# A change to a kernel

A Trainium2 kernel in raw Bass. Each change is traced through the code before it is run; then its result is given, and at the end why.

## The inputs

From the reference program:

~~~python
kernel_name = 'mk_flamingo_gated_d2_seqx_r4_da77c8'
~~~

The reference program's inputs, by name, type and shape:

~~~text
x: float32 [4, 512, 512]
fside_BxS2xS2_0: float32 [4, 512, 512]
ctx_1024: float32 [4, 512, 256]
fside_BxSx2_0: float32 [4, 512, 2]
g_xattn: float32 [2]
g_ffn: float32 [2]
L0_ffn_gate_w: float32 [8, 512]
L0_ffn_gate_b: float32 [8]
L0_ffn_W1: float32 [8, 256, 512]
L0_ffn_W2: float32 [8, 512, 256]
L0_ffn_W3: float32 [8, 256, 512]
L0_ffn_Ws1: float32 [256, 512]
L0_ffn_Ws2: float32 [512, 256]
L0_ffn_Ws3: float32 [256, 512]
L1_xattn_Wq: float32 [512, 512]
L1_xattn_Wkv: float32 [256, 1024]
L1_xattn_Wout: float32 [512, 512]
L1_xattn_bout: float32 [512]
L1_ffn_router_w: float32 [8, 512]
L1_ffn_w1: float32 [8, 512, 128]
L1_ffn_w2: float32 [8, 128, 512]
L1_ffn_w3: float32 [8, 512, 128]
~~~

## The kernel

This version passes the check below. Parts that the changes do not touch are left out, as marked.

~~~python
import math
from contextlib import ExitStack, contextmanager
import numpy as np
import concourse.bass as bass
from concourse import mybir
P = 128
F32 = mybir.dt.float32
BF16 = mybir.dt.bfloat16
F16 = mybir.dt.float16
I32 = mybir.dt.int32
U32 = mybir.dt.uint32
ALU = mybir.AluOpType
# ... lines 13 to 17 left out
ROUNDER = 12582912.0
# ... lines 19 to 22 left out
    def __init__(self, eng, sem, base=0):
        self.eng, self.sem, self.base, self.n = eng, sem, base, 0
    def step(self, ins):
        ins.then_inc(self.sem, 1)
        self.n += 1
    def wait(self):
        self.eng.wait_ge(self.sem, self.base + self.n)
# ... lines 30 to 32 left out
    def sem(name):
        held.append(nc.alloc_semaphore(f"{prefix}{name}"))
        return held[-1]
# ... lines 36 to 49 left out
def flamingo_gated_stack(nc, x, fside_sq, ctx, fside_pos, g_xattn, g_ffn, gate_w, gate_b, W1, W2, W3,
                         Ws1, Ws2, Ws3, Wq, Wkv, Wout, bout, router_w, w1, w2, w3, out):
    NB, S, D = x.shape
    TB = S // P
    NT = NB * TB
    DC = D // P
    with ExitStack() as top:
        X = top.enter_context(nc.sbuf_tensor("X", [P, NT, D], F32))
        identf = top.enter_context(nc.sbuf_tensor("identf", [P, P], F32))
        identb = top.enter_context(nc.sbuf_tensor("identb", [P, P], BF16))
        tg = top.enter_context(nc.sbuf_tensor("tg", [P, 4], F32))
        ln_eps = top.enter_context(nc.sbuf_tensor("ln_eps", [P, 1], F32))
        PS = top.enter_context(nc.psum_tensor("PS", [P, 8, 512], F32))
        tables = nc.dram_tensor("rope_tables", (NB, P, 2, S), F32).ap()
        k_raw = nc.dram_tensor("k_raw", (NB * DC, P, S), F32).ap()
        k_parts = nc.dram_tensor("k_parts", (NB, 3, D, S), BF16).ap()
# ... lines 66 to 83 stand in the diff
    IC = I0 // P
    with ExitStack() as s:
        def sb(name, shape, dt=F32):
            return s.enter_context(nc.sbuf_tensor(name, shape, dt))
        sem = s.enter_context(signals(nc, "l0_"))
        class Linear:
            def __init__(self, n, k, xin, win):
# ... lines 91 to 95 left out
                self.root = sb(f"root{n}", [P, self.kc])
# ... lines 97 to 125 left out
        xh = sb("xh", [P, TB, D])
        guw = sb("guw", [P, 4, D])
        dw = sb("dw", [P, 4, I0])
        stats = sb("stats", [P, NB * TB, 6])
        mv = sb("mv", [P, NB * TB, 2])
        sd = sb("sd", [P, NB * TB])
        rstd = sb("rstd", [P, NB * TB])
# ... lines 133 to 140 left out
        up = Linear("_up", D, xh, guw)
# ... lines 142 to 146 left out
        side = SideJobs(nc, sb, sem, PS, identf, ctx, fside_pos, Wkv, tables_dram, k_raw, v_dram)
# ... lines 148 to 152 left out
        var_ready = sem("var_ready")
        sd_ready = sem("sd_ready")
        shift_ready = sem("shift_ready")
        hs_ready = sem("hs_ready")
        silu_ready = sem("silu_ready")
# ... lines 158 to 163 stand in the diff
        block = s.enter_context(nc.Block())
        @block.sync
        def _(sp):
# ... lines 167 to 170 left out
            sp.dma_start(gates[:, 0:2], g_xattn.partition_broadcast(P)).then_inc(gates_loaded, 16)
            sp.dma_start(gates[:, 2:4], g_ffn.partition_broadcast(P)).then_inc(gates_loaded, 16)
            sp.dma_start(X[:, TB:, :], x_v[:, TB:, :]).then_inc(x_loaded[1], 16)
            for i in range(NB + 1):
                side.sync_store(sp, i, 0)
                if i < NB - 1:
                    sp.wait_ge(up.scales_ready, i + 1)
                    sp.dma_start(guw[:], fside_v[i + 1]).then_inc(up.w_loaded, 16)
                if 1 <= i < NB:
# ... lines 180 to 186 stand in the diff
            pool.memset(identb[:], 0.0).then_inc(consts_ready, 1)
            pool.memset(ln_eps[:], LN_EPS).then_inc(consts_ready, 1)
            pool.wait_ge(consts_ready, 3)
            for m in (identf, identb):
                pool.affine_select(out=m[:], in_=m[:], compare_op=ALU.not_equal, fill=1.0, base=0,
                                   pattern=[[-1, P]], channel_multiplier=1).then_inc(consts_ready, 1)
            pool.memset(before[:], 1.0).then_inc(counting_ready, 1)
            pool.memset(ones_b[:], 1.0).then_inc(counting_ready, 1)
            pool.wait_ge(counting_ready, 2)
            pool.affine_select(out=before[:], in_=before[:], compare_op=ALU.is_gt, fill=0.0, base=0,
                               pattern=[[1, P]], channel_multiplier=-1).then_inc(counting_ready, 1)
            side.pool_start(pool)
            def add_batch(b):
                for t in range(TB):
                    pool.wait_ge(y_ready, b * TB + t + 1)
                    rows = X[:, b * TB + t, :]
                    nc.gpsimd.tensor_tensor(rows, y[:, t, :], rows, ALU.add).then_inc(x_updated, 1)
# ... lines 204 to 338 left out
        def _(act):
            def root(L, b):
                act.wait_ge(L.ratio_ready, b + 1)
                nc.scalar.activation(L.root[:], L.ratio[:], ACT.Sqrt).then_inc(L.root_ready, 1)
# ... lines 343 to 357 left out
            def take_up_w(u, half, bank):
                act.wait_ge(up.wqT_done, 2 * u + half + 1)
                nc.scalar.activation(up.wqT[:, 2 * half:2 * half + 2, :], PS[:, bank:bank + 2, :], ACT.Copy,
                                     bias=-ROUNDER).then_inc(up.wqT_ready, 1)
            def take_down_w(d):
                act.wait_ge(down.wqT_done, d + 1)
                nc.scalar.activation(down.wqT[:], PS[:, 4:6, :], ACT.Copy, bias=-ROUNDER).then_inc(down.wqT_ready, 1)
            def take_down_x(d):
                act.wait_ge(down.xqT_done, d + 1)
                nc.scalar.activation(down.xqT[:], PS[:, 4:7:2, :], ACT.Copy, bias=-ROUNDER).then_inc(down.xqT_ready, 1)
            def norm_root(b):
                tiles = slice(b * TB, (b + 1) * TB)
                act.wait_ge(var_ready, b + 1)
                nc.scalar.activation(sd[:, tiles], mv[:, tiles, 1], ACT.Sqrt, bias=ln_eps[:]).then_inc(sd_ready, 1)
# ... lines 372 to 376 left out
            def normalize(b):
                act.wait_ge(shift_ready, b)
                act.wait_ge(up.x_scaled, b)
                for t in range(b * TB, (b + 1) * TB):
                    last = nc.scalar.activation(xh[:, t % TB, :], X[:, t, :], ACT.Identity, bias=row_shift[:, t % TB:t % TB + 1],
                                                scale=rstd[:, t:t + 1])
                last.then_inc(up.x_ready, 1)
            def bring_root():
                nc.scalar.activation(spare_root[:], ln_eps[:], ACT.Sqrt)
            norm_root(0)
            side.scalar_start(act)
            for i in range(NB):
# ... lines 389 to 396 left out
                root(up, u)
# ... lines 398 to 402 left out
                if d >= 0:
                    root(down, d)
# ... lines 405 to 419 left out
                if u == 0:
                    act.wait_ge(gates_loaded, 32)
                    nc.scalar.activation(tg[:], gates[:], ACT.Tanh).then_inc(tg_ready, 1)
# ... lines 423 to 434 left out
            root(down, d)
# ... lines 436 to 438 left out
            shift_w(down, d)
            take_wsc_row(down, d, 4)
# ... lines 441 to 446 stand in the diff
            side.scalar(act, NB, 6)
        @block.vector
        def _(v):
            ch = Chain(v, steps)
            def row_stats(b):
                tiles = range(b * TB, (b + 1) * TB)
                for t in tiles:
                    ch.step(nc.vector.bn_stats(stats[:, t, :], X[:, t, :]))
                ch.wait()
                for t in tiles:
                    last = nc.vector.bn_aggr(mv[:, t, :], stats[:, t, :])
                last.then_inc(var_ready, 1)
            def row_scales(b):
                tiles = slice(b * TB, (b + 1) * TB)
                v.wait_ge(sd_ready, b + 1)
                ch.step(nc.vector.reciprocal(rstd[:, tiles], sd[:, tiles]))
                ch.wait()
            def row_shifts(b):
                row_scales(b)
                tiles = slice(b * TB, (b + 1) * TB)
                nc.vector.scalar_tensor_tensor(row_shift[:], mv[:, tiles, 0], -1.0, rstd[:, tiles], ALU.mult, ALU.mult).then_inc(shift_ready, 1)
            def normalize(b):
                row_scales(b)
                for t in range(b * TB, (b + 1) * TB):
                    last = nc.vector.tensor_scalar(xh[:, t % TB, :], X[:, t, :], mv[:, t, 0:1], rstd[:, t:t + 1],
                                                   ALU.subtract, ALU.mult)
# ... lines 473 to 481 left out
            def ratio(L, b):
# ... lines 483 to 485 left out
                ch.step(nc.vector.reciprocal(L.inv_w[:], L.amax[:, L.kc:]))
                ch.wait()
                nc.vector.tensor_tensor(L.ratio[:], L.amax[:, 0:L.kc], L.inv_w[:], ALU.mult).then_inc(L.ratio_ready, 1)
            def s_columns(L, b):
                v.wait_ge(L.root_ready, b + 1)
                ch.step(nc.vector.tensor_scalar(L.s_col[:], L.root[:], QUANT_EPS, None, ALU.max))
                ch.wait()
                nc.vector.reciprocal(L.rs_col[:], L.s_col[:]).then_inc(L.s_cols_ready, 1)
# ... lines 494 to 496 left out
            def w_scales(L, b):
# ... lines 498 to 502 left out
                nc.vector.reciprocal(L.inv_scale[:, 4:8], L.scale[:, 4:8]).then_inc(L.scales_ready, 1)
# ... lines 504 to 506 left out
            def x_scales(L, b):
# ... lines 508 to 512 left out
                nc.vector.reciprocal(L.inv_scale[:, 0:4], L.scale[:, 0:4]).then_inc(L.x_scaled, 1)
            def take_up_x(b):
                for half, bank in ((0, 2), (1, 0)):
                    v.wait_ge(up.xqT_done, 2 * b + half + 1)
                    nc.vector.tensor_scalar(up.xqT[:, 2 * half:2 * half + 2, :], PS[:, bank:bank + 2, :], ROUNDER, None,
                                            ALU.subtract).then_inc(up.xqT_ready, 1)
# ... lines 519 to 528 left out
            def gate_scale(b):
                ch.step(nc.vector.tensor_scalar(gated_scale[:], down.scale[:, 0:4], tg[:, 0:1], None, ALU.mult))
                ch.wait()
            def take_down(b, tiles):
                v.wait_ge(down.wsc_row_ready, b + 1)
                if b:
                    v.wait_ge(x_updated, b * TB)
# ... lines 536 to 539 left out
            def add_rows(b, t):
                v.wait_ge(y_ready, b * TB + t + 1)
                rows = X[:, b * TB + t, :]
                nc.vector.tensor_tensor(rows, y[:, t, :], rows, ALU.add).then_inc(x_updated, 1)
# ... lines 544 to 605 left out
            v.wait_ge(down.x_ready, NB * TB)
            scale_w(down, d, 6, 256)
            w_scales(down, d)
# ... lines 609 to 620 stand in the diff
        self.IC = inner // P
        self.NT = tokens // P
        self.tiles = 2 * self.NT + experts - 1
UNROLL = 4
FIRST = 2
class Weights:
    FILLS, RING = 6, 4
    def __init__(self, nc, sb, sem, PS, identf, W13, W2, shared13, shared2, W1_d, W2_d, W3_d, Ws1, Ws2, Ws3):
        self.nc, self.PS, self.identf, self.W13, self.W2 = nc, PS, identf, W13, W2
        self.shared13, self.shared2 = shared13, shared2
        self.E, self.I, self.D = W1_d.shape
# ... lines 632 to 638 left out
        self.sources = [(Ws1.rearrange(rows, p=P), Ws3.rearrange(rows, p=P), Ws2.rearrange(rows, p=P))]
# ... lines 640 to 663 left out
    def scalar(self, act, f):
# ... lines 665 to 667 left out
        else:
            out = self.W13[:, n - 1, part, :] if part < self.DC else self.W2[:, n - 1, part - self.DC, :]
        act.wait_ge(self.filled, f + 1)
        self.nc.scalar.copy(out, self.PS[:, f % self.RING, :]).then_inc(self.taken, 1)
def shared_weights(keep, inner, d):
# ... lines 673 to 679 stand in the diff
    assert NB == 4
    TURNS = (2, 0, 3, 1)
    BUFFER = (0, 1, 0, 0)
    LATE = (2, 3)
    NS = moe.NT // 2
    with ExitStack() as s:
# ... lines 686 to 705 stand in the diff
        rwT_ready = sem("rwT_ready")
        pick_ready = sem("pick_ready")
        var_ready = sem("var_ready")
        sd_ready = sem("sd_ready")
        xh_ready = sem("xh_ready")
        x_turned = sem("x_turned")
        xT_ready = sem("xT_ready")
        xT_stored = sem("xT_stored")
        lT_done = sem("lT_done")
        lT_ready = sem("lT_ready")
        l_turned = sem("l_turned")
        logits_ready = sem("logits_ready")
        xn_stored = sem("xn_stored")
        first_idx_ready, first_gathered = sem("first_idx_ready"), sem("first_gathered")
        steps = sem("norm_steps")
        xn_v = xn_dram.rearrange("(b t p) d -> b p t d", p=P, t=TB)
        router = Router(nc, sb, sem, PS[:, 4, :], moe, before, ones_b, logits, gate_b_row, True, weights, pos,
                        tile_set, token_of, xh[:].rearrange("p t d -> p (t d)").bitcast(F16))
        shared13, shared2 = shared_weights(shared_w, I, D)
        turned = Weights(nc, sb, sem, PS, identf, W13, W2, shared13, shared2, *raw)
# ... lines 726 to 738 left out
        def front(first_set, turn, logit, up, down, set_of, choose, count, place):
# ... lines 740 to 769 left out
            rows(3, (2, 3), last_logits, nothing)
            hidden(4, 1, 0, nothing, count)
            hidden(5, 1, 1, nothing, nothing)
# ... lines 773 to 784 stand in the diff
        @block.vector
        def _(v):
            ch = Chain(v, steps)
            def norm(n):
                b = TURNS[n]
                for t in range(TB):
                    ch.step(nc.vector.bn_stats(stats[:, t, :], X[:, b * TB + t, :]))
                ch.wait()
# ... lines 793 to 802 stand in the diff
                    last = nc.vector.tensor_scalar(xh[:, t, :], X[:, b * TB + t, :],
                                                   mv[:, t, 0:1], rstd[:, t:t + 1], ALU.subtract, ALU.mult)
                last.then_inc(xh_ready, 1)
            def add(j):
                v.wait_ge(z_ready, j + 1)
                nc.vector.tensor_tensor(X[:, j, :], X[:, j, :], Z[j % ZR][:], ALU.add).then_inc(added, 1)
            for c in range(DC):
                if c == 0:
                    last = nc.vector.tensor_copy(pick[:], identf[:, 0:E])
                else:
# ... lines 813 to 821 stand in the diff
            v.wait_ge(gb_loaded, 16)
            v.wait_ge(x_turned, NB * DC)
            v.wait_ge(xn_stored, NB * 16)
            router.vector(v, lambda: add(2))
            for j in range(3, NS):
                add(j)
            router.vector_end(v)
        @block.scalar
        def _(act):
            act.wait_ge(rw_turned, 1)
# ... lines 832 to 845 stand in the diff
                        act.wait_ge(lT_done, (1, 3)[n - 2])
                        act.wait_ge(xT_stored, 16 * (n - 1))
                    nc.scalar.copy(xT[BUFFER[n]][:, c, :], PS[:, c, :]).then_inc(xT_ready, 1)
                if n < NB - 1:
                    root(n + 1)
                if TURNS[n] in LATE:
                    act.wait_ge(xT_ready, (n + 1) * DC)
                    act.dma_start(xT_late[TURNS[n] - LATE[0]], xT[BUFFER[n]][:]).then_inc(xT_stored, 16)
# ... lines 854 to 856 left out
                nc.scalar.copy(lT[:], PS[:, 4, :]).then_inc(lT_ready, 1)
            def logit(n):
                b = TURNS[n]
# ... lines 860 to 862 left out
            def take_z(j):
# ... lines 864 to 866 left out
                nc.scalar.activation(Z[j % ZR][:], PS[:, 7, :], ACT.Copy, scale=tgate).then_inc(z_ready, 1)
# ... lines 868 to 875 left out
            front(first_set, turn, logit, take_hidden, take_z, lambda f: turned.scalar(act, f),
                  lambda: router.scalar(act, True), lambda: None, lambda: router.scalar_place(act))
# ... lines 878 to 885 stand in the diff
                    pool.wait_ge(down_done, b * TB)
                nc.gpsimd.tensor_tensor(HT[:, i, :], SG[:], UP[:], ALU.mult).then_inc(HT_ready, 1)
# ... lines 888 to 892 left out
            store(2)
            gate(0, 1)
            store(3)
            gate(1, 0)
            gate(1, 1)
            pool.wait_ge(xn_stored, 16 * NB)
            pool.wait_ge(router.token_of_ready, 1)
            rows, idx = first_rows
            for k in range(FIRST):
                pool.tensor_copy(idx[:, k:k + 1], token_of[:, k:k + 1]).then_inc(first_idx_ready, 1)
                pool.wait_ge(first_idx_ready, k + 1)
                pool.nop(nofuse=True)
                pool.indirect_dma_start(out=rows[k][:], out_offset=None, in_=xn_dram,
                                        in_offset=bass.IndirectOffsetOnAxis(ap=idx[:, k:k + 1].bitcast(U32), axis=0)).then_inc(first_gathered, 16)
# ... lines 907 to 913 stand in the diff
            pe.wait_ge(rwT_ready, 1)
            def first_set():
# ... lines 916 to 928 stand in the diff
                for c in range(DC):
                    pe.wait_ge(xT_ready, n * DC + c + 1)
                    last = nc.tensor.matmul(PS[32 * c:32 * c + 32, 4, :], rwT[:, c, :], xT[BUFFER[n]][:, c, :], start=True, stop=True)
                last.then_inc(lT_done, 1)
            def logit(n):
                pe.wait_ge(lT_ready, n + 1)
                pe.wait_ge(pick_ready, DC)
                for t in range(TB):
                    last = nc.tensor.matmul(PS[:, 4, t * E:(t + 1) * E], lT[:, t * P:(t + 1) * P], pick[:], start=True, stop=True)
# ... lines 938 to 957 left out
class Router:
    def __init__(self, nc, sb, sem, bank, moe, before, ones_b, logits, gate_b_row, softmax_first, weights, pos,
                 tile_set, token_of, onehot):
        self.nc, self.bank, self.moe, self.before, self.ones_b, self.logits = nc, bank, moe, before, ones_b, logits
        self.gate_b_row, self.softmax_first, self.weights, self.pos = gate_b_row, softmax_first, weights, pos
        self.tile_set, self.token_of = tile_set, token_of
        E, NT, R = moe.E, moe.NT, moe.tiles
# ... lines 965 to 1021 left out
        last = [(k, t) for k in range(2) for t in range(self.moe.NT)][-1]
# ... lines 1023 to 1027 left out
    def scalar_place(self, act):
        act.wait_ge(self.placed, 1)
        self.nc.scalar.copy(self.token_of[:], self.bank[:, 0:self.moe.tiles]).then_inc(self.token_of_ready, 1)
# ... lines 1031 to 1038 left out
    def tensor(self, pe):
# ... lines 1040 to 1043 left out
        self.nc.tensor.matmul(self.bank[:, n:2 * n], self.ones_b[:], m, start=True, stop=True).then_inc(self.ranks_done, 1)
    def vector(self, v, meanwhile):
        nc, E, NT, R = self.nc, self.moe.E, self.moe.NT, self.moe.tiles
        ch = Chain(v, self.steps)
# ... lines 1048 to 1058 left out
        if self.softmax_first:
            do(nc.vector.tensor_reduce(self.top[:, 0, :], self.logits[:], AX.X, ALU.max))
            nc.vector.tensor_tensor(self.rank[:], self.logits[:], over_e(self.top[:, 0, :]), ALU.subtract).then_inc(self.shifted, 1)
# ... lines 1062 to 1080 left out
        else:
            v.wait_ge(self.mask_ready, 1)
            nc.vector.tensor_tensor(self.first[:], self.top[:, 1, :], self.top[:, 0, :], ALU.subtract).then_inc(self.shifted, 1)
# ... lines 1084 to 1120 left out
        nc.vector.tensor_copy(self.pos[:], self.posf[:]).then_inc(self.slots_ready, 1)
# ... lines 1122 to 1127 left out
class KeyRotation:
    LAG = 1
    STEPS = 7
    def __init__(self, nc, sb, sem, k_raw, tables_dram, k_parts):
        self.nc, self.k_raw, self.tables_dram, self.k_parts = nc, k_raw, tables_dram, k_parts
        self.NB, _, _, self.S = tables_dram.shape
# ... lines 1134 to 1136 left out
        self.raw = [sb(f"k_raw{k}", [P, 1, self.S]) for k in range(2)]
# ... lines 1138 to 1151 left out
    def sync_start(self, sp):
        sp.dma_start(self.tab[:], self.tables_dram.rearrange("b p k s -> p b k s")).then_inc(self.tab_loaded, 16)
    def sync(self, sp, group, turn):
# ... lines 1155 to 1157 left out
        if unit:
# ... lines 1159 to 1161 left out
            sp.dma_start(self.raw[k][:, 0, :], self.k_raw[bass.ds(m, 1)].rearrange("a p s -> p (a s)")).then_inc(self.raw_loaded[k], 16)
# ... lines 1163 to 1171 left out
    def vector(self, v, group, turn):
# ... lines 1173 to 1177 left out
        raw, swapped, parts = self.raw[k][:], self.swapped[:], self.parts[k]
        ch = Chain(v, self.steps, m * self.STEPS)
# ... lines 1180 to 1190 left out
        else:
# ... lines 1192 to 1201 left out
            nv.tensor_tensor(parts[:, 2:3, :], raw, parts[:, 1:2, :], ALU.subtract).then_inc(self.cut, 1)
def expert_tiles(nc, PS, ident, moe, W13, W2, tile_set, token_of, xn_dram, y_dram, keys, first_rows):
    I, IC, T, dt = moe.I, moe.IC, moe.tiles, moe.dt
    D = xn_dram.shape[1]
    DC = D // P
    U = UNROLL
    with ExitStack() as s:
        def sb(name, shape, dt=F32):
            return s.enter_context(nc.sbuf_tensor(f"{moe.name}_{name}", shape, dt))
        sem = s.enter_context(signals(nc, f"{moe.name}_"))
        idx = sb("idx", [P, U], I32)
        G = first_rows + [sb(f"G{k}", [P, D], dt) for k in range(FIRST, U)]
# ... lines 1214 to 1234 left out
        def pipelined(eng, stages, beside=None):
            deepest = max(lag for _, lag in stages)
            G = 2 * U
# ... lines 1238 to 1259 left out
        def _(pool):
            def gather(j, k):
# ... lines 1262 to 1267 left out
                pool.tensor_copy(idx[:, k:k + 1], token_of[:, bass.ds(j, 1)]).then_inc(idx_ready, 1)
# ... lines 1269 to 1361 left out
class Combine:
    def __init__(self, nc, sb, sem, X, dt, weights, pos, tgate, y_dram, ring, homes=()):
        self.nc, self.X, self.weights, self.pos, self.tgate, self.y_dram, self.ring = nc, X, weights, pos, tgate, y_dram, ring
        self.NT, D = X.shape[1], X.shape[2]
# ... lines 1366 to 1372 left out
    def pool(self, pool, t):
# ... lines 1374 to 1376 left out
        for k in range(2):
            pool.indirect_dma_start(out=self.rows[r][k], out_offset=None, in_=self.y_dram,
                                    in_offset=bass.IndirectOffsetOnAxis(ap=self.pos[:, k, t:t + 1].bitcast(U32), axis=0),
                                    ).then_inc(self.fetched[r], 16)
    def vector_start(self, v):
        self.nc.vector.tensor_scalar(self.tw[:], self.weights[:], self.tgate, None, ALU.mult).then_inc(self.tw_ready, 1)
# ... lines 1383 to 1385 left out
        ch = Chain(v, self.steps, t)
# ... lines 1387 to 1390 left out
def combine_and_store(nc, X, moe, weights, pos, tgate, y_dram, out):
    NT = moe.NT
    with ExitStack() as s:
        def sb(name, shape, dt=F32):
            return s.enter_context(nc.sbuf_tensor(f"{moe.name}c_{name}", shape, dt))
        sem = s.enter_context(signals(nc, f"{moe.name}c_"))
        rows = Combine(nc, sb, sem, X, moe.dt, weights, pos, tgate, y_dram, 4)
# ... lines 1398 to 1413 left out
            for t in range(NT):
                rows.vector(v, t)
# ... lines 1416 to 1422 stand in the diff
    with ExitStack() as s:
        def sb(name, shape, dt=F32):
            return s.enter_context(nc.sbuf_tensor(f"f0_{name}", shape, dt))
        W13 = sb("W13", [P, E, D // P, 2 * I])
        W2T = sb("W2", [P, E, moe.IC, D])
        tile_set = sb("tile_set", [P, moe.tiles], I32)
        token_of = sb("token_of", [P, moe.tiles], I32)
        first_rows = [sb(f"G{k}", [P, D]) for k in range(FIRST)]
# ... lines 1431 to 1437 stand in the diff
    SECOND = {0: 6, 4: 3}
    KINDS = [("x", 0), ("x", 1)] + [("k", n) for n in range(4)] + [("v", n) for n in range(4)]
# ... lines 1440 to 1443 left out
    def __init__(self, nc, sb, sem, PS, identf, ctx, fside_pos, Wkv, tables_dram, k_raw, v_dram):
        self.nc, self.PS, self.bank, self.identf = nc, PS, PS[:, self.BANK, :], identf
        self.fside_pos, self.Wkv, self.tables_dram, self.k_raw, self.v_dram = fside_pos, Wkv, tables_dram, k_raw, v_dram
        self.NB, self.S, C = ctx.shape
        self.NPOS = fside_pos.shape[2]
        self.CC, self.TB, self.D = C // P, self.S // P, Wkv.shape[1] // 2
        self.DC, self.NH = self.D // P, self.D // HEAD
        S = self.S
        assert self.CC == 2 and self.DC == 4 and self.TB == 4
        self.ctx_v = ctx.rearrange("b (t p) c -> b p t c", p=P)
        self.wkv = sb("wkv", [P, self.CC, 2 * self.D])
        self.cin = sb("cin", [P, self.TB, C])
        self.pos = sb("pos", [self.NPOS, S])
# ... lines 1457 to 1504 left out
    def sync_start(self, sp):
        sp.dma_start(self.cin[:], self.ctx_v[0]).then_inc(self.ctx_loaded, 16)
        sp.dma_start(self.pos[:], self.fside_pos[0].rearrange("s p -> p s"), allow_slow_non_contiguous=True).then_inc(self.pos_loaded, 16)
        sp.dma_start(self.wkv[:], self.Wkv.rearrange("(c p) n -> p c n", p=P)).then_inc(self.wkv_loaded, 16)
    def sync_store(self, sp, i, half):
        for b, kind, n in [job for slot in (self.schedule[i][:4], self.schedule[i][4:])[half] for job in slot]:
# ... lines 1511 to 1513 left out
            if kind == "r" and b < self.NB - 1:
                sp.wait_ge(self.made, self.count(b, kind, n))
                sp.dma_start(self.pos[:], self.fside_pos[b + 1].rearrange("s p -> p s"), allow_slow_non_contiguous=True).then_inc(self.pos_loaded, 16)
            if kind == "k":
                sp.wait_ge(self.taken, self.count(b, kind, n))
                sp.dma_start(self.k_raw[b * self.DC + n], self.kf[:, n, :]).then_inc(self.k_stored, 16)
            if kind == "v":
                sp.wait_ge(self.taken, self.count(b, kind, n))
                sp.dma_start(self.v_dram[b, :, :, n, :].rearrange("c p n -> p c n"),
# ... lines 1523 to 1611 left out
        ch = Chain(pool, self.steps_wave, b * self.WAVES)
# ... lines 1613 to 1634 left out
    def pool_tables(self, pool, b):
# ... lines 1636 to 1641 left out
        pool.dma_start(self.tables_dram[b], self.tab[:]).then_inc(self.tab_stored, 16)
    def pool_end(self, pool):
        pool.wait_ge(self.tab_stored, 16 * self.NB)
def rotate_and_cut(eng, ch, src, swapped, turned, tab, n, parts, ready):
# ... lines 1646 to 1660 left out
    eng.tensor_tensor(parts[2], turned, parts[1], ALU.subtract).then_inc(ready, 1)
class LateTiles:
    DOWN = (6, 0, 1, 6, 6, 6, 6, 6)
    def __init__(self, nc, sem, X, PS, identf, late, work, homes):
        keep, self.xT_dram, self.tgate = late
        self.nc, self.X, self.PS, self.identf, self.homes = nc, X, PS, identf, homes
# ... lines 1667 to 1669 left out
        self.I = I = 2 * P
        self.IC = I // P
        self.W13, self.W2 = shared_weights(keep, I, X.shape[2])
# ... lines 1673 to 1689 left out
        last = self.nc.tensor.matmul(self.bank(n), self.homes[k][:, c, t * P:(t + 1) * P], self.W13[:, c, :], start=(c == 0), stop=(c == self.DC - 1))
# ... lines 1691 to 1718 left out
        last = self.nc.tensor.matmul(self.PS[:, self.DOWN[n], :], self.HT[n % 2][:, c * P:(c + 1) * P], self.W2[:, c, :],
                                     start=(c == 0), stop=(c == self.IC - 1))
        if c == self.IC - 1:
            last.then_inc(self.down_done, 1)
    def add(self, v, n):
        v.wait_ge(self.down_done, n + 1)
        x = self.X[:, self.first + n, :]
        self.nc.vector.scalar_tensor_tensor(x, self.PS[:, self.DOWN[n], :], self.tgate, x, ALU.mult, ALU.add).then_inc(self.added, 1)
class LastStage:
    def __init__(self, nc, sem, X, PS, identf, identb, tg, ln_eps, ffn, early, xT, Q6, K6, tab, qf, swapped, parts):
        router_w, w1, w2, w3, out = ffn
        self.nc, self.X, self.PS, self.identf, self.identb, self.ln_eps = nc, X, PS, identf, identb, ln_eps
        self.router_w, self.w1, self.w2, self.w3 = router_w, w1, w2, w3
        self.E, self.D, self.I = E, D, I = w1.shape
        self.NT, self.DC, self.TB = NT, DC, TB = X.shape[1], D // P, 4
        self.NB, self.HE = NT // TB, E // 2
        HE = self.HE
        assert HE * I == 512 and DC == 4 and E * DC == 32
        self.tgate = tg[:, 3:4]
        self.SIDE = PS[:, 7, :]
        self.W13 = early[:].rearrange("p a c d -> p (a c d)").bitcast(BF16).rearrange("p (c m e i) -> p c m e i", c=DC, m=2, e=E)
        self.W2T = K6[0][:].rearrange("p o h s -> p (o h s)").rearrange("p (e d) -> p e d", e=E)
        self.xT = xT
        self.xb = [Q6[0][:, k].rearrange("p h s -> p (h s)").rearrange("p (c n) -> p c n", c=DC) for k in range(2)]
        self.xh = [Z[:].rearrange("p o h s -> p (o h s)").bitcast(F32).rearrange("p (t d) -> p t d", t=TB) for Z in (Q6[1], K6[1])]
# ... lines 1744 to 1750 left out
        self.lT = qf[:, 0, :]
# ... lines 1752 to 1765 left out
        self.rw = parts[:].rearrange("p i s -> p (i s)").bitcast(F32)[0:E, 0:D]
# ... lines 1767 to 1769 left out
        self.stats = piece([NT, 6])
        self.mv = piece([NT, 2])
        self.sd = piece([NT])
        self.rstd = piece([NT])
# ... lines 1774 to 1778 left out
        self.rw_loaded, self.w13_loaded, self.w2_loaded = f1("rw_loaded"), [f1(f"w13_loaded{h}") for h in range(2)], f1("w2_loaded")
        self.consts_ready, self.rw_turned, self.rwT_ready = f1("consts_ready"), f1("rw_turned"), f1("rwT_ready")
        self.pick_ready = f1("pick_ready")
        self.steps_norm, self.var_ready, self.sd_ready, self.xh_ready = f1("steps_norm"), f1("var_ready"), f1("sd_ready"), f1("xh_ready")
# ... lines 1783 to 1794 left out
    def sync(self, sp):
        sp.dma_start(self.rw, self.router_w).then_inc(self.rw_loaded, 16)
# ... lines 1797 to 1800 left out
    def pool_load_up(self, pool, h):
        for e in range(h * self.HE, (h + 1) * self.HE):
            for m, w in enumerate((self.w1, self.w3)):
                pool.dma_start(self.W13[:, :, m, e, :], w[e].rearrange("(c p) i -> p c i", p=P)).then_inc(self.w13_loaded[h], 16)
    def pool_load_down(self, pool):
        pool.dma_start(self.W2T, self.w2.rearrange("e i d -> i e d")).then_inc(self.w2_loaded, 16)
# ... lines 1807 to 1821 left out
    def pool_main(self, pool):
        TB, HE, I = self.TB, self.HE, self.I
# ... lines 1824 to 1847 left out
    def tile_statistics(self, t):
        self.nc.vector.bn_stats(self.stats[:, t, :], self.X[:, t, :]).then_inc(self.steps_norm, 1)
    def aggregates(self, v, b, n=1):
# ... lines 1851 to 1853 left out
        last.then_inc(self.var_ready, n)
# ... lines 1855 to 1858 left out
    def row_roots(self, v, b, n=2):
        v.wait_ge(self.sd_ready, b + n)
        self.nc.vector.reciprocal(self.rstd[:, self.tiles(b, n)], self.sd[:, self.tiles(b, n)]).then_inc(self.roots_ready, 1)
        v.wait_ge(self.roots_ready, 1 if b < 2 else b)
    def normalize(self, v, b):
# ... lines 1864 to 1868 left out
        last.then_inc(self.xh_ready, 1)
    RANK, GATE = 5, 3
    def choose_rank(self, v, b):
        nc, TB, E = self.nc, self.TB, self.E
# ... lines 1873 to 1883 left out
        nc.vector.tensor_tensor(self.shifted, self.logits, self.top.unsqueeze(2).to_broadcast([P, TB, E]), ALU.subtract).then_inc(self.shifted_ready, 1)
# ... lines 1885 to 1893 left out
        nc, TB, E = self.nc, self.TB, self.E
# ... lines 1895 to 1906 left out
    def vector_main(self, v):
        nc, PS, TB, NB, NT = self.nc, self.PS, self.TB, self.NB, self.NT
# ... lines 1909 to 1915 left out
        def add(j):
            v.wait_ge(self.y_done, j + 1)
            nc.vector.scalar_tensor_tensor(self.X[:, j, :], PS[:, 5 + j % 2, :], self.tgate, self.X[:, j, :], ALU.mult, ALU.add).then_inc(self.x_added, 1)
# ... lines 1919 to 1932 left out
    def root(self, act, b, n=2):
        act.wait_ge(self.var_ready, b + n)
        self.nc.scalar.activation(self.sd[:, self.tiles(b, n)], self.mv[:, self.tiles(b, n), 1], ACT.Sqrt, bias=self.ln_eps[:]).then_inc(self.sd_ready, n)
# ... lines 1936 to 1948 left out
    def take_router(self, act, b):
# ... lines 1950 to 1952 left out
        self.nc.scalar.copy(self.lT, self.SIDE).then_inc(self.lT_ready, 1)
    def scalar_main(self, act):
        nc, PS, TB, NB, NT = self.nc, self.PS, self.TB, self.NB, self.NT
# ... lines 1956 to 1985 left out
    def turn_x(self, pe, b, c):
        nc = self.nc
        if (b, c) == (0, 0):
            pe.wait_ge(self.rw_loaded, 16)
# ... lines 1990 to 1993 left out
        if c == 0:
            pe.wait_ge(self.xh_ready, b + 1)
# ... lines 1996 to 2015 left out
        nc, PS, TB, DC, E, HE, NT = self.nc, self.PS, self.TB, self.DC, self.E, self.HE, self.NT
# ... lines 2017 to 2073 left out
def attention(nc, X, PS, identf, identb, ones_b, tg, ln_eps, tgate, Wq, Wout, bout, tables_dram, k_parts, v_dram, routed,
              late_work, ffn):
    NT, D = X.shape[1], X.shape[2]
    NB, TB, DC, S = NT // 4, 4, D // P, 512
# ... lines 2078 to 2091 left out
    with ExitStack() as s:
        def sb(name, shape, dt=F32):
            return s.enter_context(nc.sbuf_tensor(f"a_{name}", shape, dt))
        sem = s.enter_context(signals(nc, "a_"))
        early = sb("early", [P, 2, DC, D])
        wq, xh = early[:, 0], early[:, 1]
# ... lines 2098 to 2104 left out
        E = [keep[:, 0:4 * S].rearrange("p (h s) -> p h s", s=S), sb("E1", [P, 4, S])]
        xT = sb("xT", [P, DC, S])
        stats = sb("stats", [P, TB, 6])
        mv = sb("mv", [P, TB, 2])
        sd = sb("sd", [P, TB])
        rstd = sb("rstd", [P, TB])
# ... lines 2111 to 2121 left out
        weights, pos, ys, ffn_gate = routed
        rows = Combine(nc, sb, sem, X, F32, weights, pos, ffn_gate, ys, 4, [attnT[1][:, d, :] for d in range(DC)])
# ... lines 2124 to 2132 left out
        var_ready, sd_ready, xh_ready, bias_added = sem("var_ready"), sem("sd_ready"), sem("xh_ready"), sem("bias_added")
# ... lines 2134 to 2157 left out
        f1 = LastStage(nc, sem, X, PS, identf, identb, tg, ln_eps, ffn, early, xT, Q6, K6, tab[0], qf, swapped, parts)
# ... lines 2159 to 2162 left out
        def before(b, c, n):
# ... lines 2164 to 2267 left out
        def _(sp):
# ... lines 2269 to 2271 left out
            def load_kv(unit):
# ... lines 2273 to 2280 left out
                sp.dma_start(V[k][:].rearrange("p t h d -> p (t h d)"), v_dram[bass.ds(unit[0], 1), k].rearrange("a p t n -> p (a t n)")).then_inc(kv_loaded[k], 16)
            def turn(b, c):
# ... lines 2283 to 2286 left out
                if unit[1] == 0:
# ... lines 2288 to 2292 left out
                    sp.dma_start(tab[0][:], tables_dram[bass.ds(unit[0], 1)].rearrange("a p k s -> p (a k) s")).then_inc(tab_loaded, 16)
# ... lines 2294 to 2361 left out
        def _(pe):
            B = PS[:, 7, :]
            def do(kind, unit, extra):
# ... lines 2365 to 2371 left out
                if kind == "x":
                    pe.wait_ge(xh_ready, b + 1)
# ... lines 2374 to 2507 left out
        def _(act):
# ... lines 2509 to 2528 left out
            def turn(b, c):
# ... lines 2530 to 2583 left out
                def root(nb):
                    act.wait_ge(var_ready, nb + 1)
                    nc.scalar.activation(sd[:], mv[:, :, 1], ACT.Sqrt, bias=ln_eps[:]).then_inc(sd_ready, 1)
# ... lines 2587 to 2615 left out
        def _(v):
# ... lines 2617 to 2631 left out
            last.then_inc(var_ready, 1)
            v.wait_ge(sd_ready, 1)
# ... lines 2634 to 2637 left out
            last.then_inc(xh_ready, 1)
# ... lines 2639 to 2643 left out
            def turn(b, c):
# ... lines 2645 to 2650 left out
                if measured:
                    chs = Chain(v, steps_norm, measured * NORM)
                    first, collect = MEASURE_AT.get(measured, (0, 4))
                    for t in range(TB):
                        def stat(t=t):
                            v.wait_ge(rows.tile_added, measured * TB + t + 1)
                            if t == 0:
                                v.wait_ge(sd_ready, measured)
                            chs.step(nc.vector.bn_stats(stats[:, t, :], X[:, bass.ds(measured * TB + t, 1), :].rearrange("p a d -> p (a d)")))
                        at(first + t, stat)
                    def aggregate():
# ... lines 2662 to 2665 left out
                        last.then_inc(var_ready, 1)
                    at(collect, aggregate)
                nb = batch_to_norm(b, c)
                if nb is not None:
                    chn = Chain(v, steps_norm, nb * NORM + TB)
                    def normalize(tiles):
                        if tiles[0] == 0:
                            v.wait_ge(sd_ready, nb + 1)
# ... lines 2674 to 2680 left out
                        if tiles[-1] == TB - 1:
                            last.then_inc(xh_ready, 1)
                    def add_bias(tiles):
                        if nb == 0:
                            v.wait_ge(tbias_loaded, 16)
                            nc.vector.tensor_scalar(tbias[:], tbias[:], tgate, None, ALU.mult).then_inc(tbias_ready, 1)
                            v.wait_ge(tbias_ready, 1)
                        if tiles[0] == 0:
                            v.wait_ge(xh_ready, nb + 1)
# ... lines 2690 to 2712 left out
                if is_unit(*m):
                    chm = Chain(v, steps_max, (n_unit(m) - 1) * MAXCUT)
                    def cut_max():
# ... lines 2716 to 2726 left out
                        nc.vector.tensor_tensor(mcut[:, :, 2, :], ntop[:], mcut[:, :, 1, :], ALU.subtract).then_inc(mcut_ready, 1)
# ... lines 2728 to 2753 left out
                if (b, c) == (NB - 1, 2):
                    def first_rows():
# ... lines 2756 to 2821 left out
~~~

## The check

Each version is built for the chip and then run in the instruction-level simulator with its race detector on. The run must end, and the outputs must be finite and agree with the reference within bounds. A version can fail by a data race, a semaphore race, a deadlock, NaN or inf, wrong values, a read of memory that it has not written, or a refusal by the build. The simulator fills memory that was never written with NaN and refuses most reads of bytes that still belong to an earlier tile.

## Change 1, to the kernel above

~~~diff
--- before.py
+++ after.py
@@ -66,18 +66,22 @@
         v_dram = nc.dram_tensor("v_units", (NB, DC, P, TB, (P // HEAD) * 2 * HEAD), F32).ap()
         before = top.enter_context(nc.sbuf_tensor("before", [P, P], BF16))
         ones_b = top.enter_context(nc.sbuf_tensor("ones_b", [P, P], BF16))
-        l0_xattn(nc, X, PS, identf, identb, tg, ln_eps, before, ones_b, x, fside_sq, ctx, g_xattn, g_ffn, fside_pos, Wkv, tables, k_raw, v_dram)
         weights = top.enter_context(nc.sbuf_tensor("l0_weights", [P, 2, NT], F32))
         pos = top.enter_context(nc.sbuf_tensor("l0_pos", [P, 2, NT], I32))
         shared_w = top.enter_context(nc.sbuf_tensor("shared_w", [P, 3 * 2 * D], F32))
         xT_late = nc.dram_tensor("f0_xT", (NB // 2, P, DC, S), F32).ap()
+        lead_xh = shared_w[:, 0:TB * D].rearrange("p (t d) -> p t d", t=TB)
+        lead_rw = shared_w[:, TB * D:(TB + 1) * D]
+        l0_xattn(nc, X, PS, identf, identb, tg, ln_eps, before, ones_b, x, fside_sq, ctx, g_xattn, g_ffn, fside_pos, Wkv, tables, k_raw, v_dram,
+                 (gate_w, lead_rw, lead_xh))
         ys = nc.dram_tensor("f0_y", (l0_moe(NT, W1.shape[0], W1.shape[1]).tiles * P, D), F32).ap()
         l0_ffn(nc, X, PS, identf, tg, ln_eps, before, ones_b, gate_w, gate_b, W1, W2, W3, Ws1, Ws2, Ws3, k_raw, tables, k_parts,
-               weights, pos, ys, shared_w, xT_late)
+               weights, pos, ys, shared_w, xT_late, (lead_rw, lead_xh))
         attention(nc, X, PS, identf, identb, ones_b, tg, ln_eps, tg[:, 1:2], Wq, Wout, bout, tables, k_parts, v_dram,
                   (weights, pos, ys, tg[:, 2:3]), (shared_w, xT_late, tg[:, 2:3]), (router_w, w1, w2, w3, out))
 def l0_xattn(nc, X, PS, identf, identb, tg, ln_eps, before, ones_b, x, fside_sq, ctx, g_xattn, g_ffn, fside_pos, Wkv,
-             tables_dram, k_raw, v_dram):
+             tables_dram, k_raw, v_dram, lead):
+    router_w, lead_rw, lead_xh = lead
     NB, S, D = x.shape
     TB, DC = S // P, D // P
     I0 = ctx.shape[2]
@@ -158,6 +162,9 @@
         x_updated = sem("x_updated")
         steps = sem("vector_steps")
         y_ready = sem("y_ready")
+        lead_loaded, lead_var, lead_sd, lead_ready = sem("lead_loaded"), sem("lead_var"), sem("lead_sd"), sem("lead_ready")
+        lead_tiles = range((NB - 2) * TB, (NB - 1) * TB)
+        at_lead = slice(lead_tiles.start, lead_tiles.stop)
         fside_v = fside_sq.rearrange("b (t p) d -> b p t d", p=P)
         ctx_v = ctx.rearrange("b (t p) d -> b p t d", p=P)
         x_v = x.rearrange("b (t p) d -> p (b t) d", p=P)
@@ -180,7 +187,9 @@
                     sp.wait_ge(down.scales_ready, i)
                     sp.dma_start(dw[:], ctx_v[i]).then_inc(down.w_loaded, 16)
                 side.sync_store(sp, i, 1)
+            sp.dma_start(lead_rw[0:router_w.shape[0], :], router_w).then_inc(lead_loaded, 16)
             side.sync_end(sp)
+            sp.wait_ge(lead_loaded, 16)
         @block.gpsimd
         def _(pool):
             pool.memset(identf[:], 0.0).then_inc(consts_ready, 1)
@@ -441,6 +450,8 @@
             side.scalar(act, NB, 3)
             shift_x(down, d)
             take_down_w(d)
+            act.wait_ge(lead_var, 1)
+            nc.scalar.activation(sd[:, at_lead], mv[:, at_lead, 1], ACT.Sqrt, bias=ln_eps[:]).then_inc(lead_sd, 1)
             side.scalar(act, NB, 4)
             take_down_x(d)
             side.scalar(act, NB, 5)
@@ -609,12 +620,27 @@
             scale_x(down, d, 6, 0)
             x_scales(down, d)
             gate_scale(d)
+            v.wait_ge(x_updated, (NB - 1) * TB)
+            for t in lead_tiles:
+                ch.step(nc.vector.bn_stats(stats[:, t, :], X[:, t, :]))
+            ch.wait()
+            for t in lead_tiles:
+                last = nc.vector.bn_aggr(mv[:, t, :], stats[:, t, :])
+            last.then_inc(lead_var, 1)
+            v.wait_ge(lead_sd, 1)
+            ch.step(nc.vector.reciprocal(rstd[:, at_lead], sd[:, at_lead]))
+            ch.wait()
+            for t in lead_tiles:
+                last = nc.vector.tensor_scalar(lead_xh[:, t - lead_tiles.start, :], X[:, t, :], mv[:, t, 0:1], rstd[:, t:t + 1],
+                                               ALU.subtract, ALU.mult)
+            last.then_inc(lead_ready, 1)
             for t in range(TB):
                 take_down(d, (t,))
                 if t:
                     add_rows(d, t - 1)
             add_rows(d, TB - 1)
             v.wait_ge(x_updated, NB * TB)
+            v.wait_ge(lead_ready, 1)
 class Moe:
     def __init__(self, name, tokens, experts, inner, dt):
         self.name, self.E, self.I, self.dt = name, experts, inner, dt
@@ -673,7 +699,7 @@
     at13 = d // P * 2 * inner
     return (keep[:, 0:at13].rearrange("p (c i) -> p c i", c=d // P), keep[:, at13:at13 + inner // P * d].rearrange("p (c n) -> p c n", n=d))
 def moe_front(nc, X, PS, identf, ln_eps, moe, router_w, before, ones_b, gate_b, weights, pos,
-              tile_set, token_of, xn_dram, W13, W2, shared_w, xT_late, tgate, raw, first_rows):
+              tile_set, token_of, xn_dram, W13, W2, shared_w, xT_late, tgate, raw, first_rows, lead):
     NB, TB = moe.NT // 4, 4
     D = X.shape[2]
     DC, E, I, IC = D // P, moe.E, moe.I, moe.IC
@@ -686,20 +712,19 @@
         def sb(name, shape, dt=F32):
             return s.enter_context(nc.sbuf_tensor(f"{moe.name}r_{name}", shape, dt))
         sem = s.enter_context(signals(nc, f"{moe.name}_"))
+        rw, lead_xh = lead
         xh = sb("xh", [P, TB, D])
         xT = [sb(f"xT{k}", [P, DC, TB * P]) for k in range(2)]
         stats = sb("stats", [P, TB, 6])
         mv = sb("mv", [P, TB, 2])
         sd = sb("sd", [P, TB])
         rstd = sb("rstd", [P, TB])
-        rw = sb("rw", [P, D])
         rwT = sb("rwT", [P, DC, 32])
-        lT = rw
+        lT = sb("lT", [P, D])
         pick = sb("pick", [P, E])
         assert D == TB * P and 32 * DC == P
         logits = sb("logits", [P, moe.NT, E])
         gate_b_row = sb("gate_b", [P, E])
-        rw_loaded = sem("rw_loaded")
         gb_loaded = sem("gb_loaded")
         rw_turned = sem("rw_turned")
         rw_zeroed = sem("rw_zeroed")
@@ -773,12 +798,13 @@
             rows(6, (4,), nothing, place)
             rows(7, (5, 6), nothing, nothing)
             down(7)
+        def rows_of(n):
+            return xh if n else lead_xh
         def of_batch(b):
             return xT[BUFFER[TURNS.index(b)]]
         block = s.enter_context(nc.Block())
         @block.sync
         def _(sp):
-            sp.dma_start(rw[0:E, :], router_w).then_inc(rw_loaded, 16)
             sp.dma_start(gate_b_row[:], gate_b.partition_broadcast(P)).then_inc(gb_loaded, 16)
             turned.sync(sp)
             sp.wait_ge(xT_stored, 16 * len(LATE))
@@ -793,10 +819,10 @@
                 for t in range(TB):
                     last = nc.vector.bn_aggr(mv[:, t, :], stats[:, t, :])
                 last.then_inc(var_ready, 1)
-                v.wait_ge(sd_ready, n + 1)
+                v.wait_ge(sd_ready, n)
                 ch.step(nc.vector.reciprocal(rstd[:], sd[:]))
                 ch.wait()
-                if n:
+                if n > 1:
                     v.wait_ge(x_turned, n * DC)
                     v.wait_ge(xn_stored, n * 16)
                 for t in range(TB):
@@ -813,9 +839,9 @@
                     v.wait_ge(pick_ready, c)
                     last = nc.vector.tensor_tensor(pick[:], pick[:], identf[:, c * 32:c * 32 + E], ALU.add)
                 last.then_inc(pick_ready, 1)
-            for n in range(NB):
+            for n in range(1, NB):
                 norm(n)
-            v.wait_ge(xh_ready, NB)
+            v.wait_ge(xh_ready, NB - 1)
             add(0)
             add(1)
             v.wait_ge(logits_ready, NB)
@@ -832,14 +858,13 @@
             act.wait_ge(rw_zeroed, 1)
             nc.scalar.copy(rwT[:, :, 0:E], PS[:, 6, 0:DC * E].rearrange("p (c e) -> p c e", e=E)).then_inc(rwT_ready, 1)
             def first_set():
+                act.wait_ge(xn_stored, 16)
                 for f in range(FILLS):
                     turned.scalar(act, f)
             def root(n):
-                act.wait_ge(var_ready, n + 1)
+                act.wait_ge(var_ready, n)
                 nc.scalar.activation(sd[:], mv[:, :, 1], ACT.Sqrt, bias=ln_eps[:]).then_inc(sd_ready, 1)
             def turn(n):
-                if n == 0:
-                    root(0)
                 for c in range(DC):
                     act.wait_ge(x_turned, n * DC + c + 1)
                     if c == 0 and n >= 2:
@@ -878,8 +903,9 @@
         @block.gpsimd
         def _(pool):
             def store(n):
-                pool.wait_ge(xh_ready, n + 1)
-                pool.dma_start(xn_v[TURNS[n]], xh[:]).then_inc(xn_stored, 16)
+                if n:
+                    pool.wait_ge(xh_ready, n)
+                pool.dma_start(xn_v[TURNS[n]], rows_of(n)[:]).then_inc(xn_stored, 16)
             def gate(b, i):
                 pool.wait_ge(silu_ready, b * IC + i + 1)
                 if b:
@@ -907,7 +933,6 @@
             pool.wait_ge(first_gathered, 16 * FIRST)
         @block.tensor
         def _(pe):
-            pe.wait_ge(rw_loaded, 16)
             for c in range(DC):
                 last = nc.tensor.transpose(PS[:, 6, c * E:(c + 1) * E], rw[0:E, c * P:(c + 1) * P], identf[0:E, 0:E])
             last.then_inc(rw_turned, 1)
@@ -916,13 +941,13 @@
                 for f in range(FILLS):
                     turned.tensor(pe, f)
             def turn(n):
-                pe.wait_ge(xh_ready, n + 1)
                 if n:
+                    pe.wait_ge(xh_ready, n)
                     pe.wait_ge(turned.taken, fills_in_front(n))
                     pe.wait_ge(xT_ready, n * DC)
                 for c in range(DC):
                     for t in range(TB):
-                        last = nc.tensor.transpose(PS[:, c, t * P:(t + 1) * P], xh[:, t, c * P:(c + 1) * P], identf[:])
+                        last = nc.tensor.transpose(PS[:, c, t * P:(t + 1) * P], rows_of(n)[:, t, c * P:(c + 1) * P], identf[:])
                     last.then_inc(x_turned, 1)
                 if n:
                     pe.wait_ge(logits_ready, n)
@@ -1416,7 +1441,7 @@
 def l0_moe(tiles, experts, inner):
     return Moe("f0", tiles * P, experts, inner, F32)
 def l0_ffn(nc, X, PS, identf, tg, ln_eps, before, ones_b, gate_w, gate_b, W1, W2, W3, Ws1, Ws2, Ws3,
-           k_raw, tables_dram, k_parts, weights, pos, ys, shared_w, xT_late):
+           k_raw, tables_dram, k_parts, weights, pos, ys, shared_w, xT_late, lead):
     E, I, D = W1.shape
     NT = X.shape[1]
     moe = l0_moe(NT, E, I)
@@ -1431,7 +1456,7 @@
         first_idx = sb("first_idx", [P, FIRST], I32)
         xn = nc.dram_tensor("f0_xn", (NT * P, D), F32).ap()
         moe_front(nc, X, PS, identf, ln_eps, moe, gate_w, before, ones_b, gate_b, weights, pos, tile_set, token_of, xn,
-                  W13, W2T, shared_w, xT_late, tg[:, 2:3], (W1, W2, W3, Ws1, Ws2, Ws3), (first_rows, first_idx))
+                  W13, W2T, shared_w, xT_late, tg[:, 2:3], (W1, W2, W3, Ws1, Ws2, Ws3), (first_rows, first_idx), lead)
         expert_tiles(nc, PS, identf, moe, W13, W2T, tile_set, token_of, xn, ys, (k_raw, tables_dram, k_parts), first_rows)
 class SideJobs:
     BANK = 7
~~~

### Trace

**Step 1. The hunks in order.**
1. Top level: `weights`, `pos`, `shared_w` are allocated before `l0_xattn`; views `lead_xh` and `lead_rw` are made in `shared_w`.
2. `l0_xattn` signature and semaphores `lead_loaded`, `lead_var`, `lead_sd`, `lead_ready`; `lead_tiles` and `at_lead`.
3. sync: DMA of `router_w` into `lead_rw`, with a wait.
4. scalar: a Sqrt on `mv[:, at_lead, 1]` into `sd`, after `take_down_w(d)`.
5. vector: statistics, reciprocal and normalization of one batch into `lead_xh`, before the last `take_down`.
6. `moe_front`: `rw` becomes a view, `lT` its own buffer, `rw_loaded` and its load and wait go, `rows_of(n)` appears.
7. vector `norm`: counts of `sd_ready` shift by one, `if n:` becomes `if n > 1:`, and the loop starts at 1.
8. scalar: `first_set` gains `act.wait_ge(xn_stored, 16)`; `root` count shifts; `root(0)` goes.
9. pool `store` and PE `turn`: `xh_ready` counts shift, source becomes `rows_of(n)`.
10. `l0_ffn` passes `lead` on.

**Step 2. The views.** D = 512 follows from `D == TB * P` with TB = 4. `shared_w` holds 3 * 2 * 512 = 3072 fp32 per partition. `lead_xh` is [0, 2048) and `lead_rw` is [2048, 2560). Both fit and are disjoint. `l0_xattn` now coexists with 12288 + 128 + 128 more bytes per partition (NT = 16). Its total cannot be formed, since the `Linear` and side buffers are partly left out. In `moe_front`, removed `rw` and added `lT` are 2048 bytes each, so nothing grows there.

**Step 3. The early batch, values.** `lead_tiles` is range(8, 12), which is batch 2, and `TURNS[0]` is 2. The indices agree. Is X final there? `v.wait_ge(x_updated, (NB - 1) * TB)` waits for 12, the same value that `take_down(3, ...)` awaits through `b * TB`. The vector engine's own `add_rows(d, ...)` increments come later in its order, so they cannot fill this count. Batch 3 rows change afterwards, batch 2 rows do not. Later adds in `moe_front` touch `j` below `NS` = 8 only. The values are right.

**Step 4. Hazards inside the early batch.** `ch.wait()` stands between `bn_stats` and `bn_aggr`. The last aggregate signals `lead_var`; scalar waits for 1 and writes `sd`; vector waits `lead_sd` 1, then takes the reciprocal and waits again before reading `rstd`. The Trainium skill says a same-engine read after write on VectorE needs such a semaphore, and each is there. Could scalar never reach the Sqrt? It first needs `shift_x(down, d)` and `take_down_w(d)`. The visible vector producers `w_scales(down, d)` and `x_scales(down, d)` both stand before the new vector block. No visible circle forms. The router DMA is closed by `sp.wait_ge(lead_loaded, 16)` and the normalized rows by `v.wait_ge(lead_ready, 1)`.

**Step 5. Counts in `moe_front`.** `norm(1)` increments `var_ready` to 1; `root(1)`, called in scalar `turn(0)`, waits for 1 and raises `sd_ready` to 1; `norm(1)` waits for 1. For n = 2 both counts are 2, for n = 3 both are 3. `xh_ready` becomes 1, 2, 3; PE `turn(n)` and pool `store(n)` wait for n. `norm(2)` waits `x_turned` 8 and `xn_stored` 32 before overwriting `xh`, which covers turn 1 and store 1. `norm(3)` waits 12 and 48. `norm(1)` is the first writer of `xh` and needs neither wait for the data, because turn 0 and store 0 use `lead_xh`.

**Step 6. Who overwrites `lead_xh`?** With I = 256 (`LateTiles` uses `2 * P` for the same `keep`), `shared13` is [0, 2048) and `shared2` is [2048, 3072), so the shared fills land on both views. Readers are the PE router transposes, PE `turn(0)` and the DMA of `store(0)`. Scalar waits `rw_turned` before anything else. Does scalar run `turn(0)` before `first_set`? The call order in `front` is left out. PE `turn(0)` writes banks 0 to 3 with no wait on `turned.taken`, though fills use `PS[:, f % self.RING, :]`, the same four banks. PE `first_set` follows safely after `turn(0)`, which ends with `xT_ready` waits up to 4. Later turns wait `fills_in_front(n)`. These waits fit turn 0 first, so scalar has met `x_turned` 4 by then. The PE readers are closed. What remains is the DMA reader, whose protection is the new `act.wait_ge(xn_stored, 16)`.

**Step 7. What can meet that 16?** Each `store(n)` increments `xn_stored` by 16. Before the change, `norm(1)` waited for `xn_stored` 16 before writing `xh`, and `store(1)` waited for `xh_ready` 2. At most one store was in flight. Now:
- `store(0)` is issued with no wait of its own.
- Scalar `turn(0)` calls `root(1)` before `first_set`, so `sd_ready` reaches 1 without any store completing.
- `norm(1)` passes, since `if n > 1:` skips the waits, and `xh_ready` reaches 1.
- `store(1)` waits only `pool.wait_ge(xh_ready, n)` with n = 1, and issues.

Two DMAs can then be in flight on one semaphore while scalar waits for 16. The Trainium skill on DMA says a semaphore counts sixteen independent engine completions, and that two in-flight DMAs sharing one let a wait pass on a mixture. It also says two DMAs through the same queue are not ordered. So 16 can be reached with part of `store(0)` still reading `lead_xh`, and scalar would write fills over those bytes.

**Step 8. Could pool order separate the stores?** Pool lines 888 to 892 are left out; they hold `store(0)`, `store(1)` and the missing `gate(0, 0)`. Only `gate(0, 0)` between the stores would delay `store(1)` behind `first_set`. Batch 0 is `TURNS` index 1, so its gate consumes data of turn 1; the visible `gate(1, 0)` likewise follows `store(3)`, batch 1's store. The natural order is `store(1)` before `gate(0, 0)`. This is an inference, but nothing printed orders `store(1)` after scalar's wait.

**Step 9. Other `xn_stored` waits.** Waits for 32 in `norm(2)` cover both stores completely, because `store(2)` needs `xh_ready` 2, which follows that wait. The 48 and 64 waits are likewise exact. Only the new 16 is ambiguous.

**Step 10. Weighing.** Counts, values and buffer layout of the early normalization hold up. The fault met first is scalar's wait for `xn_stored` 16, which increments of `store(0)` or `store(1)` can both meet. The possible overwrite of `lead_xh` under an active DMA follows from it and ranks second. The SBUF total in `l0_xattn` is an unformed remaining risk. The forecast is a semaphore race.

Verdict before the run: it fails with a semaphore race (chance of passing: 17 in 100).

### Result

The version failed with a semaphore race.

~~~text
SemaphoreRace: Activation (I-2460) waits for semaphore $187 f0_xn_stored >= 16, which can be met by Pool (I-2671) (incremented it to 16) and also by Pool (I-2673) (incremented it to 32): on hardware the wait may pass after either.
~~~

## Trying a fix

Step 7 found it. Semaphore $187 is `xn_stored`; Activation I-2460 is `first_set`'s wait for 16, Pool I-2671 (to 16) is `store(0)` and Pool I-2673 (to 32) is `store(1)`. The repair must put `store(1)` behind `store(0)`'s sixteen increments, on Pool, which issues both.

~~~diff
--- before.py
+++ after.py
@@ -906,4 +906,5 @@
                 if n:
                     pool.wait_ge(xh_ready, n)
+                    pool.wait_ge(xn_stored, 16 * n)
                 pool.dma_start(xn_v[TURNS[n]], rows_of(n)[:]).then_inc(xn_stored, 16)
             def gate(b, i):
~~~

Each later store now follows the sixteen increments of every earlier one, so scalar's 16 means `store(0)` alone. `store(0)` waits for nothing, hence no circle; for stores 2 and 3, `norm` already waited for 32 and 48 before raising `xh_ready`. Totals and buffers stay unchanged. The left-out call order in `front` and a hidden second fault after the reported wait are the remaining risks, and they weigh less than the closed fault. Chance of passing: 88 in 100.

The patched version passed the check.

The run confirms that ordering `store(1)` behind `store(0)` removes the race; the patched version was not run on a chip. The patch cures the fault but gives up any overlap of the two stores and holds Pool meanwhile. Its waits for 32 and 48 add no order. "The repair must put `store(1)` behind" is too strong: a semaphore of its own for `store(0)` would also do. Matching Pool's instructions to the stores guessed at left-out calls.

## Why change 1 failed

The rule comes from the message and the checker's rule for counts: an increment that a wait did not count, but that can also meet it, must be ordered after that wait, or after the increments that it counted. In the kernel before the change, `if n:` made `norm(1)` wait for 16 before it raised `xh_ready` to 2, so `store(1)` followed a finished `store(0)`. The change made it `if n > 1:` and added scalar's wait for 16, and nothing printed puts the increments of `store(1)` after that wait or after those of `store(0)`. On a chip (not run), the early overwrite of `lead_xh` is likely rather than shown, since the fills' exact destination lines are left out.

The trace in hindsight. The forecast was right. Step 7 decided it, and step 9 holds: 32, 48 and 64 each need every store issued so far. The views are as step 2 has them: `lead_xh` is [0, 2048), `lead_rw` [2048, 2560).

Step 8 rested on left-out pool lines; the close ids I-2671 and I-2673 make `store(1)` right after `store(0)` likely. Step 6 inferred scalar's call order in `front` and the fill destinations. The second fault, the overwrite under `store(0)`, is absent from the patched version, because scalar's wait for 16 now counts `store(0)` alone. The open space doubt of step 2 is settled, since the failing and the patched version were both built with the same buffers.

To carry over. When a wait that ordered the increments of a shared semaphore is dropped, or a wait for a lower count on it is added, check for each wait that every increment it does not count comes after the wait itself or after the increments that it counts.
